# A change to a kernel

A Trainium2 kernel in raw Bass. Each change is traced through the code before it is run; then its result is given, and at the end why.

## The inputs

The reference program's inputs, by name, type and shape:

~~~text
x: float32 [8, 128, 256]
ctx_2048: float32 [8, 128, 256]
L0_attn_Wq: float32 [256, 256]
L0_attn_Wk: float32 [256, 256]
L0_attn_Wv: float32 [256, 256]
L0_attn_Wo: float32 [256, 256]
L0_xattn_ssm_kernel: float32 [16, 256]
L0_xattn_D: float32 [16]
L0_ffn_gate_W_packed: int32 [2048, 128]
L0_ffn_gate_scales: float32 [2048, 8]
L0_ffn_up_W_packed: int32 [2048, 128]
L0_ffn_up_scales: float32 [2048, 8]
L0_ffn_down_W_packed: int32 [256, 1024]
L0_ffn_down_scales: float32 [256, 64]
~~~

## The kernel

This version passes the check below. Parts that the changes do not touch are left out, as marked.

~~~python
from contextlib import ExitStack
import concourse.bass as bass
from concourse import mybir
F32, F16, BF16, I32 = mybir.dt.float32, mybir.dt.float16, mybir.dt.bfloat16, mybir.dt.int32
F8, U8 = mybir.dt.float8e4, mybir.dt.uint8
ACT = mybir.ActivationFunctionType
ALU = mybir.AluOpType
AX = mybir.AxisListType
P = 128
B = 8
D = 256
CHUNKS = D // P
H = 16
DH = D // H
# ... lines 15 to 20 stand in the diff
MLP = 2048
STEPS = MLP // D
UNITS = STEPS * 4
RW = 4
HALF = 512
EPS = 1e-5
SCALE = 1.0 / 128 ** 0.5
NEG = -1.0e30
W_GAIN = 16.0
MAX_GAIN = 8.0
DECODE_GAIN = 2.0 ** 6 * W_GAIN
UP_SCALE = 1.0 / W_GAIN
def build(nc, x_d, ctx_d, wqkv_d, wo_d, ker_d, skip_d, gu_scale_d, down_scale_d, codes_d, out_d):
    scr = nc.dram_tensor("qk_scratch", (2, 2, 2, DH, H, HALF), F16, kind="Internal").ap()
    kscr = nc.dram_tensor("kscr", (H, 384, 2), F16, kind="Internal").ap()
    ctx = ExitStack()
    with ctx:
        def sb(name, shape, dt=F32):
            return ctx.enter_context(nc.sbuf_tensor(name, shape, dt))
        def sem(name):
            return ctx.enter_context(nc.semaphore(name))
        def view(ap, dims, offset=0):
            return bass.AP(ap.tensor, ap.offset + offset, [list(ap.ap[0])] + [list(d) for d in dims])
        X = sb("X", [P, B, D])
        XN = sb("XN", [P, B, D])
        xTh = sb("xTh", [P, CHUNKS, B * P], F16)
        xTl = sb("xTl", [P, CHUNKS, B * P], F16)
        w16 = sb("w16", [P, 2, CHUNKS, 3, D], F16)
        wqkvh, wqkvl = w16[:, 0], w16[:, 1]
        W32 = w16[:, :, :, :, :].rearrange("p a b c d -> p (a b c d)").bitcast(F32).rearrange("p (n w) -> p n w", n=2)
        wo = sb("wo", [P, CHUNKS, D])
        Ys = sb("Ys", [P, H, 2, B, YROW])
        arena = sb("arena", [P, 9728])
        kx = arena[:, 0:3072].rearrange("p (m b h i) -> p m b h i", m=2, b=B, h=H)
# ... lines 55 to 60 stand in the diff
        taps16 = sb("taps16", [H, 384, 2], F16)
        Z = arena[:, 0:4096].rearrange("p (r n) -> p r n", r=2)
        spare = XN[:, :, :].rearrange("p b d -> p (b d)")
        xh32 = xTh[:, :, :].rearrange("p c t -> p (c t)").bitcast(F32)
        xl32 = xTl[:, :, :].rearrange("p c t -> p (c t)").bitcast(F32)
        SOON = 2
        def codes(j):
            return (spare[:, 0:768] if j < SOON else arena[:, 5632 + 768 * (j % 2):6400 + 768 * (j % 2)]).bitcast(I32)
        def scales(j):
            return spare[:, 768:1536] if j < SOON else arena[:, 7168 + 768 * (j % 2):7936 + 768 * (j % 2)]
        def bits(j):
            return (xh32[:, 0:384] if j < SOON else arena[:, 8704:9088]).bitcast(I32)
        def bits2(j):
            return (xl32[:, 0:768] if j < SOON else arena[:, 4608:5376]).bitcast(I32)
        Wa = sb("Wa", [P, 4, 2, 768], F16)
        Wb = sb("Wb", [P, 4, 2, 768], F16)
# ... lines 77 to 80 left out
        QK = sb("QK", [P, 2, 2, H // 2, HALF], F16)
# ... lines 82 to 85 left out
        ih = late[:, 2048:3072].bitcast(F16).rearrange("p (r t) -> p r t", r=IR)
        il = late[:, 3072:4096].bitcast(F16).rearrange("p (r t) -> p r t", r=IR)
# ... lines 88 to 92 left out
        nat = [[(nat_a[:, 4096 * g + 2048 * k:4096 * g + 2048 * k + 2048] if 2 * g + k < 3 else
                 pvs[:, :, :].rearrange("p a b -> p (a b)").bitcast(F16)).rearrange(
# ... lines 95 to 97 left out
        minus = num[0:2, :, :].rearrange("p h d -> p (h d)").bitcast(F16)[:, 0:HALF]
        rec = sb("rec", [P, H])
        o_sb = sb("o_sb", [P, 2, D])
        oT = sb("oT", [P, 2, CHUNKS, P])
        qx = sb("qx", [P, 2, 2 * H, 16])
        R = sb("R", [P, 2, 2 * H, HD])
# ... lines 104 to 112 left out
        mp = sb("mp", [P, 2, 2 * H], F16)
        mT = sb("mT", [2 * H, 2, P], F16)
# ... lines 115 to 117 left out
        identh = sb("identh", [P, P], F16)
# ... lines 119 to 129 left out
        s_toep = [sem(f"s_toep{g}") for g in range(2)]
# ... lines 131 to 145 left out
        s_tap = sem("s_tap")
        s_kscr = sem("s_kscr")
        s_kv = [sem("s_kv0"), sem("s_kv1")]
        s_kvh = sem("s_kvh")
        s_kvl = [sem("s_kvl0"), sem("s_kvl1")]
        s_y, s_ys = [sem(f"s_y{c}") for c in range(2)], [sem(f"s_ys{c}") for c in range(2)]
# ... lines 152 to 173 left out
        s_il_last = sem("s_il_last")
        s_ilv = sem("s_ilv")
        s_fin, s_out = sem("s_fin"), sem("s_out")
        block = ctx.enter_context(nc.Block())
        CONV_EARLY = 8
        EARLY = 4
        DECODE_AHEAD = 7
        WARM = (13, 2, 1)
        ORDER = ([(j, n, g) for g in range(2) for j in range(EARLY) for n in range(2)]
                 + [(j, n, g) for j in range(EARLY, STEPS) for n in range(2) for g in range(2)])
        last_of = {j: u for u, (j, _, _) in enumerate(ORDER)}
        def late_decode(u, at):
            j, rest = divmod(u - at + DECODE_AHEAD, 4)
            return [j] if rest == 0 and EARLY <= j < STEPS else []
        def lo_done(u):
            return (s_ilv, u + 1) if u < 2 * EARLY - 1 else (s_il, u - 2 * EARLY + 2)
        def conv_bank(h, lc):
            return bank[2 + (2 * h + lc) % 4] if h < CONV_EARLY else bank[6 + lc]
        def head_group(g):
            return g % 2, [4 * (g // 2) + j for j in range(4)]
        def load_codes(q, j):
            r = j % 2
            if j == 0:
                q.wait_ge(s_xt, 4)
            if j == SOON:
                for lc in range(2):
                    q.wait_ge(s_y[lc], H)
            before = j - 1 if j < SOON else j - 2
            if before >= 0:
                q.wait_ge(s_w32, 2 * (before + 1))
            q.dma_start(codes(j), codes_d[j]).then_inc(s_code[r], 16)
            q.dma_start(scales(j)[:, 0:512], bass.AP(
                gu_scale_d.tensor, gu_scale_d.offset + j * 8 * 512,
                [[512, 8], [0, 16], [1, 512]])).then_inc(s_code[r], 16)
            q.dma_start(scales(j)[:, 512:768], bass.AP(
                down_scale_d.tensor, down_scale_d.offset + j * 8 * D,
                [[D, 8], [0, 16], [1, D]])).then_inc(s_code[r], 16)
        @block.sync
        def _(sp):
            def load_x(pr, n):
                sp.dma_start(X[:, 2 * pr:2 * pr + 2 * n, :],
                             x_d[2 * pr:2 * pr + 2 * n].rearrange("b t d -> t b d")).then_inc(s_x[pr], 16)
            def load_w(w):
                sp.dma_start(wqkv32[:, :, w, :],
                             wqkv_d[w].rearrange("(c p) n -> p c n", p=P)).then_inc(s_w[w], 16)
            def load_ctx(m):
                sp.dma_start(kx[:, m], ctx_d[m]).then_inc(s_ctx[m], 16)
            def load_skip():
                sp.dma_start(taps[:, :], ker_d).then_inc(s_skip, 16)
# ... lines 223 to 230 stand in the diff
                             bass.AP(kscr.tensor, kscr.offset + 2 + 8 * g * 768,
                                     [[2, P], [768, 8], [1, 2 * D]])).then_inc(s_toep[g], 16)
            def load_wo():
                sp.dma_start(wo[:, :, :], wo_d.rearrange("(c p) n -> p c n", p=P)).then_inc(s_w[3], 16)
            def fill_minus():
                sp.wait_ge(s_const, 2)
                for g in range(2):
                    for par in range(2):
                        sp.dma_start(QK[64 * par + 48:64 * par + 50, g, 1],
                                     view(minus, [[0, H // 2], [1, HALF]])).then_inc(s_minus, 16)
            def store_qk(g, k, m):
                sp.wait_ge(s_qkl, 4 * g + 2 * k + m + 1)
                for part in range(2):
                    sp.dma_start(scr[g, k, part, :, 8 * m:8 * m + 8],
                                 nat[g][k][:, m, part, :]).then_inc(s_scr[2 * g + k], 16)
            def pack_qk(g, k):
                sp.wait_ge(s_scr[2 * g + k], 64)
                for par in range(2):
                    for first, parts, row in ((0, 2, 0), (0, 1, 32)) if k == 0 else ((0, 1, 0), (0, 2, 16)):
                        src = scr[g, k, first:first + parts, :, par::2].rearrange("s d h t -> (s d) h t")
                        rows = 64 * par + row
                        sp.dma_start(QK[rows:rows + 16 * parts, g, k, :, :],
                                     src).then_inc(s_pack[g][k], 16)
            def max_rows(b):
                sp.wait_ge(s_mt, b + 1)
                for par in range(2):
                    rows = 64 * par + 48
                    sp.dma_start(QK[rows:rows + 2, b // 4, 0, :, P * (b % 4):P * (b % 4) + P],
                                 mT[H * par:H * par + H, b % 2, :]).then_inc(s_rows[b % 2], 16)
            def early_codes(j):
                load_codes(sp, j)
# ... lines 262 to 285 left out
            max_rows(0)
            pack_qk(1, 0)
            max_rows(1)
            pack_qk(1, 1)
            early_codes(1)
            max_rows(2)
            load_wo()
            max_rows(3)
            early_codes(2)
            max_rows(4)
            early_codes(3)
            max_rows(5)
            max_rows(6)
# ... lines 299 to 308 stand in the diff
            z = [0]
            def own(ins):
                z[0] += 1
                ins.then_inc(s_zero, 1)
                pool.wait_ge(s_zero, z[0])
            own(g_.memset(ident[:, :], 0.0))
            g_.affine_select(out=ident[:, :], in_=ident[:, :], compare_op=ALU.not_equal, fill=1.0, base=0,
                             pattern=[[-1, P]], channel_multiplier=1).then_inc(s_const, 1)
            own(g_.memset(nhalf[:, :], -0.5))
            own(g_.memset(eps[:, :], EPS))
            g_.memset(minus, -MAX_GAIN).then_inc(s_const, 1)
            def rstds(ln, n0, n):
                if ln == 0:
# ... lines 322 to 333 left out
            rstd_x(0, 2)
            make_ones()
            rstd_x(2, 2)
            rstd_x(4, 4)
            half = [slice(0, 64), slice(64, P)]
            for m, keep, base in ((above, ALU.is_ge, 0), (below, ALU.is_ge, -1)):
                sign = 1 if m is above else -1
                own(g_.memset(m[:, :], 0.0))
                for rows in half:
                    own(g_.affine_select(out=m[rows, :], in_=m[rows, :], compare_op=keep, fill=NEG, base=base,
                                         pattern=[[-sign, 65]], channel_multiplier=sign))
            own(g_.memset(identb[:, :], 0.0))
            g_.affine_select(out=identb[:, :], in_=identb[:, :], compare_op=ALU.not_equal, fill=1.0, base=0,
# ... lines 347 to 361 stand in the diff
            for h in range(KPR):
                products(h)
            own(g_.memset(later[:, :], 1.0))
            g_.affine_select(out=later[:, :], in_=later[:, :], compare_op=ALU.is_gt, fill=0.0, base=0,
                             pattern=[[-1, P]], channel_multiplier=1).then_inc(s_const, 1)
            own(g_.memset(guard[:, :], 0.0))
            own(g_.affine_select(out=guard[:, :], in_=guard[:, :], compare_op=ALU.not_equal, fill=NEG,
                                 base=-(P - 1), pattern=[[0, 1]], channel_multiplier=1))
            own(g_.memset(identh[:, :], 0.0))
            g_.affine_select(out=identh[:, :], in_=identh[:, :], compare_op=ALU.not_equal, fill=1.0, base=0,
                             pattern=[[-1, P]], channel_multiplier=1).then_inc(s_const, 1)
            def max_pieces(b):
                r = b % 2
                pool.wait_ge(s_mhi, b + 1)
                hi = view(mp[:, r], [[16, 2], [4, 2], [1, 4]])
                lo = view(mp[:, r], [[16, 2], [4, 2], [1, 4]], 8)
                by_half = [[4, 2], [8, 2], [1, 4]]
                g_.tensor_tensor(lo, view(ms[:, r], by_half), hi, ALU.subtract).then_inc(s_mch, 1)
            def conv_products(b, lc):
                r = b % 2
                if lc == 0:
# ... lines 383 to 387 left out
                rows, convolved, q = 1024 * lc, YROW * (B * lc + b), 16 * H * lc
                every = [2 * B * YROW, H]
                g_.tensor_tensor(view(Z[:, r], [[64, H], [1, NPAIR], [NSLOT, HD]], rows),
                                 view(Ys[:, 0, 0], [every, [DIAG, NPAIR], [1, HD]], convolved),
                                 view(qx[:, r], [[16, H], [1, NPAIR], [1, HD]], q), ALU.mult).then_inc(s_z, 1)
                g_.tensor_tensor(view(Z[:, r], [[64, H], [1, 3], [NSLOT, HD]], rows + NPAIR),
                                 view(Ys[:, 0, 0], [every, [DIAG - 1, 3], [1, HD]], convolved + DIAG - 1),
                                 view(qx[:, r], [[16, H], [-1, 3], [1, HD]], q + 7), ALU.mult).then_inc(s_z, 1)
# ... lines 396 to 400 left out
                        pool.wait_ge(s_v, B)
                    else:
                        pool.wait_ge(s_ffl, j)
                g_.tensor_tensor(W32[:, nib, :], bits(j)[:, 192 * nib:192 * nib + 192].bitcast(F8),
                                 scales(j), ALU.mult).then_inc(s_w32, 1)
            def act_lo(u):
                pool.wait_ge(s_ih, u + 1)
                if u >= IR:
                    pool.wait_ge(s_down, u - IR + 1)
                g_.tensor_tensor(il[:, u % IR], val[:, u % VR], ih[:, u % IR], ALU.subtract).then_inc(s_il, 1)
            def rstd_cross(b):
                pool.wait_ge(s_veps[1], b + 1)
                rstds(1, b, 1)
# ... lines 414 to 454 stand in the diff
            decode_scale(1, 1)
            max_pieces(5)
            rstd_cross(0)
            conv_products(0, 0)
            decode_scale(2, 0)
            decode_scale(2, 1)
            rstd_cross(1)
            conv_products(0, 1)
            rstd_cross(2)
            conv_products(1, 0)
            max_pieces(6)
            conv_products(1, 1)
            rstd_ffn(0)
# ... lines 468 to 500 left out
        def _(sc):
            s_ = nc.scalar
            def weight_hi(w):
                sc.wait_ge(s_w[w], 16)
                s_.activation(wqkvh[:, :, w, :], wqkv32[:, :, w, :], ACT.Copy).then_inc(s_wh, 1)
            def x_hi(pr):
                sc.wait_ge(s_xt, pr + 1)
                s_.activation(xTh[:, :, 256 * pr:256 * pr + 256].rearrange("p c (b t) -> p b c t", b=2),
                              bank[pr % 2][:, :].rearrange("p (b c t) -> p b c t", b=2, c=2),
                              ACT.Copy).then_inc(s_xth, 1)
            def q_hi(g, n):
                sc.wait_ge(s_qk, 4 * g + n + 1)
                s_.activation(nat[g][n // 2][:, n % 2, 0, :], bank[2 + n][:, :],
                              ACT.Copy).then_inc(s_qkh, 1)
            def v_out(b):
                sc.wait_ge(s_v, b + 1)
                s_.activation(vaug[:, b, :, 0:DH],
                              bank[6 + b % 2][:, 0:D].rearrange("p (h d) -> p h d", h=H),
                              ACT.Copy).then_inc(s_vs, 1)
# ... lines 520 to 526 stand in the diff
                sc.wait_ge(s_y[lc], h + 1)
                s_.activation(view(Ys[:, h, lc], [[YROW, B], [DIAG, NPAIR], [1, HD]]),
                              conv_bank(h, lc)[:, 0:320].rearrange("p (b d m) -> p b d m", b=B, d=NPAIR),
                              ACT.Copy).then_inc(s_ys[lc], 1)
            def wrap_round(g):
                for lc in range(2):
                    sc.wait_ge(s_ys[lc], 4 * g + 4)
                rows = Ys[:, 4 * g, 0]
                every = [YROW, 4 * 2 * B]
                s_.activation(view(rows, [every, [1, 4]], 4 * DIAG + 4), view(rows, [every, [1, 4]], 4 * DIAG),
                              ACT.Copy).then_inc(s_wrap, 1)
                s_.activation(view(rows, [every, [DIAG, 3], [1, 3]], HD),
                              view(rows, [every, [DIAG, 3], [1, 3]], DIAG + 5), ACT.Copy).then_inc(s_wrap, 1)
            def max_hi(b):
                sc.wait_ge(s_ms, b + 1)
                if b >= 2:
                    sc.wait_ge(s_mpt, b - 1)
                s_.activation(view(mp[:, b % 2], [[16, 2], [4, 2], [1, 4]]),
                              view(ms[:, b % 2], [[4, 2], [8, 2], [1, 4]]), ACT.Copy).then_inc(s_mhi, 1)
                exp_max(b)
            def exp_max(b):
                sc.wait_ge(s_ms, b + 1)
                if b >= 4:
                    sc.wait_ge(s_och, 4 * (b - 4) + 1)
                s_.activation(em[:, b % 4, :], ms[:, b % 2], ACT.Exp, scale=-SCALE * MAX_GAIN).then_inc(s_em, 1)
            def probs(b, p):
                n = 2 * b + p
                sc.wait_ge(s_stt, n + 1)
                if n >= 2:
                    sc.wait_ge(s_pv, 2 * (n - 1))
                s_.activation(PT[:, 2 * (n % 2):2 * (n % 2) + 2].rearrange("p g h t -> p g (h t)"), psum[:, 2:4, :],
                              ACT.Exp, scale=SCALE).then_inc(s_exp, 1)
            def pv_out(b):
                sc.wait_ge(s_pv, 4 * b + 4)
                if b >= 2:
                    sc.wait_ge(s_tok, b - 1)
                else:
                    sc.wait_ge(s_scr[3], 64)
                s_.activation(pvs[:, b % 2, :], bank[4 + b % 2][:, :], ACT.Copy).then_inc(s_pvs, 1)
            def w_hi_step(j):
                sc.wait_ge(s_w32, 2 * (j + 1))
                if j == 0:
                    for n in range(3):
                        sc.wait_ge(s_scr[n], 64)
                if j == 2:
                    sc.wait_ge(s_wl, 3)
                if j >= RW:
                    sc.wait_ge(s_down, last_of[j - RW] + 1)
                s_.activation(Wh[j % RW], W32[:, :, :], ACT.Copy, scale=DECODE_GAIN).then_inc(s_ffh, 1)
            def act_hi(u):
                sc.wait_ge(s_act, u + 1)
                if u >= IR:
                    sc.wait_ge(s_down, u - IR + 1)
                s_.activation(ih[:, u % IR], val[:, u % VR], ACT.Copy).then_inc(s_ih, 1)
            def gate_gelu(u):
                if u == 0:
                    sc.wait_ge(s_s, 2 * B)
                    sc.wait_ge(s_stt, 2 * B)
                sc.wait_ge(s_g, u + 1)
                if u >= VR:
                    sc.wait_ge(*lo_done(u - VR))
                s_.activation(val[:, u % VR], bank[2 * (u % 2)][:, :], ACT.Gelu_apprx_tanh,
                              scale=1.0 / W_GAIN).then_inc(s_gel, 1)
            def ln_eps(ln, b):
                sc.wait_ge(s_mv[ln], b + 1)
                s_.activation(veps[:, b:b + 1], mv[:, b, 1:2], ACT.Identity, bias=eps[:, 0:1]).then_inc(s_veps[ln], 1)
            def ln_apply(ln, b):
                sc.wait_ge(s_x1 if ln == 1 else s_x2, b + 1)
                sc.wait_ge(s_rstd[ln], b + 1)
                if ln == 1 and b == 0:
                    sc.wait_ge(s_w32, 2 * SOON)
                s_.activation(XN[:, b, :], X[:, b, :], ACT.Identity, bias=shift[:, b:b + 1],
                              scale=rstd[:, b:b + 1]).then_inc(s_xn[ln], 1)
            def take_heads(b):
                sc.wait_ge(s_ot, b + 1)
                if b >= 2:
                    sc.wait_ge(s_proj, b - 1)
                s_.activation(oT[:, b % 2], bank[7][:, 0:D].rearrange("p (c t) -> p c t", c=2),
                              ACT.Copy).then_inc(s_ott, 1)
            def take_out(b):
                sc.wait_ge(s_proj, b + 1)
                s_.activation(X[:, b, :], bank[7][:, 0:D], ACT.Copy).then_inc(s_x1, 1)
            def take_max(b):
                sc.wait_ge(s_mpt, b + 1)
                if b >= 2:
                    sc.wait_ge(s_rows[b % 2], 32 * (b // 2))
                s_.activation(mT[:, b % 2, :], bank[7][0:2 * H, 0:P],
                              ACT.Copy).then_inc(s_mt, 1)
            def take_query(b):
                sc.wait_ge(s_qt, b + 1)
                if b >= 2:
                    sc.wait_ge(s_z, 4 * (b - 2) + 4)
                s_.activation(view(qx[:, b % 2], [[16, 2 * H], [HD, 2], [1, HD]]),
                              view(bank[6][:, :], [[HD, 2 * H], [0, 2], [1, HD]]),
                              ACT.Copy).then_inc(s_qx, 1)
            def take_ffn(b):
                sc.wait_ge(s_yt, b + 1)
                s_.activation(xTh[:, :, P * b:P * b + P],
                              bank[7][:, 0:D].rearrange("p (c t) -> p c t", c=2),
                              ACT.Copy).then_inc(s_yth, 1)
            def decode_hi(j):
                w_hi_step(j)
            weight_hi(0)
            x_hi(0)
            weight_hi(1)
            weight_hi(2)
            x_hi(1)
            q_hi(0, 0)
            q_hi(0, 1)
            q_hi(0, 2)
# ... lines 637 to 689 stand in the diff
            max_hi(1)
            conv_out(10, 1)
# ... lines 692 to 698 stand in the diff
            conv_out(12, 1)
# ... lines 700 to 707 stand in the diff
            conv_out(14, 1)
            probs(1, 0)
            max_hi(3)
            conv_out(15, 0)
            conv_out(15, 1)
            wrap_round(3)
            probs(1, 1)
            take_max(2)
            pv_out(0)
            pv_out(1)
            max_hi(4)
            take_max(3)
            probs(2, 0)
# ... lines 721 to 817 left out
            act_hi(5)
            take_ffn(5)
            ln_apply(2, 6)
            ln_eps(2, 7)
            take_ffn(6)
            ln_apply(2, 7)
            gate_gelu(7)
            take_ffn(7)
            act_hi(6)
            for u in range(2 * EARLY, UNITS):
                gate_gelu(u)
                act_hi(u - 1)
# ... lines 830 to 835 stand in the diff
            def ln_stats(ln, b):
                v_.bn_stats(out=stats[:, b, :], in_=X[:, b, :]).then_inc(s_st[ln], 1)
                ve.wait_ge(s_st[ln], b + 1)
                v_.bn_aggr(out=mv[:, b, :], in_=stats[:, b, :]).then_inc(s_mv[ln], 1)
            def stats_x(b):
                if b in (0, 2, 4):
                    ve.wait_ge(s_x[b // 2], 16)
                ln_stats(0, b)
            def apply_x(b):
                ln_apply(0, b, 2 * (b // 2) + 2 if b < 4 else B)
            def ln_apply(ln, b, n):
                ve.wait_ge(s_rstd[ln], n)
                v_.tensor_scalar(XN[:, b, :], X[:, b, :], mv[:, b, 0:1], rstd[:, b:b + 1],
                                 ALU.subtract, ALU.mult).then_inc(s_xn[ln], 1)
            def x_lo(pr):
                ve.wait_ge(s_xth, pr + 1)
                v_.tensor_tensor(xTl[:, :, 256 * pr:256 * pr + 256].rearrange("p c (b t) -> p b c t", b=2),
                                 bank[pr % 2][:, :].rearrange("p (b c t) -> p b c t", b=2, c=2),
                                 xTh[:, :, 256 * pr:256 * pr + 256].rearrange("p c (b t) -> p b c t", b=2),
                                 ALU.subtract).then_inc(s_xtl, 1)
            def weight_lo(w):
                ve.wait_ge(s_wh, w + 1)
                v_.tensor_tensor(wqkvl[:, :, w, :], wqkv32[:, :, w, :], wqkvh[:, :, w, :],
                                 ALU.subtract).then_inc(s_wl, 1)
            def q_lo(g, n):
                ve.wait_ge(s_qkh, 4 * g + n + 1)
                v_.tensor_tensor(nat[g][n // 2][:, n % 2, 1, :], bank[2 + n][:, :],
                                 nat[g][n // 2][:, n % 2, 0, :], ALU.subtract).then_inc(s_qkl, 1)
# ... lines 864 to 886 stand in the diff
                    ve.wait_ge(s_mch, b - 1)
                ve.wait_ge(s_s, n + 1)
                v_.tensor_reduce(mx[:, b % 2, 8 * p:8 * p + 8],
                                 psum[:, 0:2, :].rearrange("p g (h t) -> p (g h) t", h=4),
                                 AX.X, ALU.max).then_inc(s_max, 1)
                if p == 1:
                    ve.wait_ge(s_max, n + 1)
                    if b == 0:
                        ve.wait_ge(s_const, 6)
                    if b >= 2:
                        ve.wait_ge(s_em, b - 1)
                    v_.tensor_scalar(ms[:, b % 2], mx[:, b % 2], guard[:, 0:1], 1.0 / MAX_GAIN,
                                     ALU.max, ALU.mult).then_inc(s_ms, 1)
            def normalise(b):
                ve.wait_ge(s_suf, b + 1)
                ve.wait_ge(s_em, b + 1)
                v_.tensor_tensor(tail[:, :, :], bank[6][:, 0:272].rearrange("p (h d) -> p h d", h=H),
                                 view(em[:, b % 4, :], [[1, H], [0, DH + 1]]), ALU.mult).then_inc(s_och, 1)
# ... lines 905 to 907 left out
                v_.tensor_tensor(view(attended, [[32, H], [1, DH + 1]]), tail[:, :, :],
                                 view(attended, [[32, H], [1, DH + 1]]), ALU.add).then_inc(s_och, 1)
                ve.wait_ge(s_och, 4 * b + 2)
                v_.reciprocal(rec[:, :], view(attended, [[32, H]], DH)).then_inc(s_och, 1)
                ve.wait_ge(s_och, 4 * b + 3)
                v_.tensor_tensor(o_sb[:, b % 2, :].rearrange("p (h d) -> p h d", h=H),
                                 view(attended, [[32, H], [1, DH]]),
                                 view(rec[:, :], [[1, H], [0, DH]]), ALU.mult).then_inc(s_och, 1)
            def codes_split(j):
# ... lines 917 to 920 left out
                v_.tensor_copy(out=t[:, 192:384].bitcast(U8),
                               in_=view(codes(j).bitcast(U8), [[4, 768]], 0)).then_inc(s_bits, 1)
                ve.wait_ge(s_bits, 5 * j + 1)
                v_.tensor_scalar(t[:, 384:576], t[:, 192:384], 0x07070707, 2, ALU.bitwise_and,
                                 ALU.logical_shift_left).then_inc(s_bits, 1)
                v_.tensor_scalar(t[:, 576:768], t[:, 192:384], 2, 0x1C1C1C1C, ALU.logical_shift_right,
                                 ALU.bitwise_and).then_inc(s_bits, 1)
            def codes_join(j):
                t = bits2(j)
                v_.tensor_scalar(t[:, 0:192], t[:, 192:384], 4, None,
# ... lines 931 to 934 left out
                v_.scalar_tensor_tensor(out=bits(j), in0=t[:, 0:384], scalar=-0x7F7F7F80, in1=t[:, 384:768],
                                        op0=ALU.bitwise_and, op1=ALU.bitwise_or).then_inc(s_bits, 1)
            def w_lo(j):
                ve.wait_ge(s_ffh, j + 1)
                v_.scalar_tensor_tensor(out=Wl[j % RW].rearrange("p a b -> p (a b)"),
                                        in0=W32[:, :, :].rearrange("p a b -> p (a b)"), scalar=DECODE_GAIN,
                                        in1=Wh[j % RW].rearrange("p a b -> p (a b)"),
                                        op0=ALU.mult, op1=ALU.subtract).then_inc(s_ffl, 1)
            def sum_slots(b, half):
# ... lines 944 to 946 left out
                v_.tensor_reduce(R[:, b % 2, H * half:H * half + H],
                                 view(Z[:, b % 2], [[NSLOT, H * HD], [1, NSLOT]], 1024 * half),
                                 AX.X, ALU.add).then_inc(s_r, 1)
            def gate_up(u):
                ve.wait_ge(s_gel, u + 1)
                ve.wait_ge(s_u, u + 1)
                v_.scalar_tensor_tensor(out=val[:, u % VR], in0=bank[2 * (u % 2) + 1][:, :], scalar=UP_SCALE,
                                        in1=val[:, u % VR], op0=ALU.mult, op1=ALU.mult).then_inc(s_act, 1)
            def act_lo(u):
# ... lines 956 to 958 left out
                v_.tensor_tensor(il[:, u % IR], val[:, u % VR], ih[:, u % IR], ALU.subtract).then_inc(s_ilv, 1)
            def stats_ffn(b):
                ve.wait_ge(s_rt, b + 1)
                v_.tensor_tensor(X[:, b, :], X[:, b, :], bank[6][:, 0:D], ALU.add).then_inc(s_x2, 1)
# ... lines 963 to 967 left out
            def ffn_lo(b):
                ve.wait_ge(s_yth, b + 1)
                v_.tensor_tensor(xTl[:, :, P * b:P * b + P],
                                 bank[7][:, 0:D].rearrange("p (c t) -> p c t", c=2),
                                 xTh[:, :, P * b:P * b + P], ALU.subtract).then_inc(s_ytl, 1)
# ... lines 973 to 988 left out
            weight_lo(1)
            stats_x(6)
            stats_x(7)
            products(0)
            x_lo(1)
            weight_lo(2)
            apply_x(4)
            q_lo(0, 0)
            apply_x(5)
            apply_x(6)
            apply_x(7)
            q_lo(0, 1)
# ... lines 1001 to 1050 stand in the diff
            decode_codes(1)
            pair_max(4, 1)
            normalise(0)
            pair_max(5, 0)
            normalise(1)
            pair_max(5, 1)
            stats_cross(0)
            decode_codes(2)
            w_lo(1)
            stats_cross(1)
            pair_max(6, 0)
            normalise(2)
            sum_slots(0, 0)
# ... lines 1064 to 1135 left out
            v_.tensor_tensor(il[:, (UNITS - 1) % IR], val[:, (UNITS - 1) % VR], ih[:, (UNITS - 1) % IR],
                             ALU.subtract).then_inc(s_il_last, 1)
            for b in range(B):
                if b in (0, 4, 6):
                    ve.wait_ge(s_down, UNITS - 1 + b // 4 + b // 6)
                v_.scalar_tensor_tensor(out=XN[:, b, :], in0=bank[4 + b // 2][:, D * (b % 2):D * (b % 2) + D],
                                        scalar=1.0 / W_GAIN, in1=X[:, b, :],
                                        op0=ALU.mult, op1=ALU.add).then_inc(s_fin, 1)
        @block.tensor
        def _(pe):
            t_ = nc.tensor
            mmul = t_.matmul
            pe.wait_ge(s_const, 1)
            def keep_busy(n):
                for i in range(n):
                    mmul(bank[6 + i % 2][:, 256:256 + P], ident[:, :], ident[:, :], start=True, stop=True)
            def transpose_x(pr):
                if pr < 2:
                    keep_busy(WARM[pr])
                for b in (2 * pr, 2 * pr + 1):
# ... lines 1156 to 1158 left out
                    for c in range(2):
                        last = t_.transpose(bank[pr % 2][:, 256 * (b % 2) + P * c:256 * (b % 2) + P * c + P],
                                            XN[:, b, P * c:P * c + P], ident[:, :])
                last.then_inc(s_xt, 1)
            def three(out, ah, al, bh, bl, chunks):
                n = 0
                for c in chunks:
                    for a, w in ((ah, bh), (ah, bl), (al, bh)):
                        ins = mmul(out, a(c), w(c), start=(n == 0), stop=(n == 3 * len(chunks) - 1))
# ... lines 1168 to 1188 left out
            def project_v(b):
# ... lines 1190 to 1194 left out
                three(bank[6 + b % 2][:, 0:D],
                      lambda c: xTh[:, c, P * b:P * b + P], lambda c: xTl[:, c, P * b:P * b + P],
                      lambda c: wqkvh[:, c, 2, :], lambda c: wqkvl[:, c, 2, :], range(2)).then_inc(s_v, 1)
            reader = {6: (s_vs, B), 7: (s_vs, B)}
            def take(n, last_reader, count):
                pe.wait_ge(*reader[n])
                reader[n] = (last_reader, count)
            def convolve(h, lc):
                if h == 0 and lc == 0:
                    pe.wait_ge(s_qkl, 8)
                if h >= CONV_EARLY:
                    take(6 + lc, s_ys[lc], h + 1)
                elif h >= 2:
                    pe.wait_ge(s_ys[lc], h - 1)
# ... lines 1209 to 1226 stand in the diff
            half = [slice(0, 64), slice(64, P)]
            def fill_masked(banks, transposed):
                dark, first = (half[1], 0) if transposed else (half[0], 64)
                for par in range(2):
                    rows = half[par]
                    mmul(view(banks[par][dark, :], [[P, 4], [1, 64]], first), identb[rows, rows],
                         view(above[rows, :], [[0, 4], [0, 64]], 64), start=True, stop=True, skip_group_check=True)
            def quadrants(banks, transposed, rows_used, b, p):
                mine, other = (1, 0) if transposed else (0, 1)
                batch = P * (b % 4)
                for j in range(4):
                    pair = 4 * p + j
                    for c in range(2):
                        first, n = (64 * c, P - 64 * c) if transposed else (0, 64 + 64 * c)
                        for par in range(2):
                            rows = slice(64 * par, 64 * par + rows_used)
                            mmul(banks[par][half[c], P * j + first:P * j + first + n],
# ... lines 1244 to 1247 left out
                for c in range(2):
                    for par in range(2):
                        rows = half[par]
                        last = mmul(view(banks[par][half[c], :], [[P, 4], [1, 64]], 64 * c), identb[rows, rows],
                                    view(m[rows, :], [[0, 4], [1, 64]], cut), start=False, stop=True,
# ... lines 1253 to 1263 left out
            def scores_t(b, p):
                n = 2 * b + p
                if n == 0:
                    for lc in range(2):
                        pe.wait_ge(s_ys[lc], CONV_EARLY)
# ... lines 1269 to 1273 left out
            def attend(b, g):
# ... lines 1275 to 1282 left out
                for j in range(4):
                    last = mmul(bank[4 + b % 2][32 * j:32 * j + DH + 1, P * g:P * g + P], vaug[:, b, 4 * g + j, :],
# ... lines 1285 to 1302 left out
            def down(u):
# ... lines 1304 to 1315 left out
                for tt in range(4):
                    b = 4 * g + tt
                    out = bank[4 + b // 2][:, D * (b % 2):D * (b % 2) + D]
                    t = slice(P * tt, P * tt + P)
                    for n, (a, w) in enumerate(((ih, Wh), (ih, Wl), (il, Wh))):
                        last = mmul(out, a[:, u % IR, t], w[j % RW][:, nib, 512:768],
# ... lines 1322 to 1349 left out
            def turn_max(b):
                take(7, s_mt, b + 1)
                pe.wait_ge(s_mch, b + 1)
                mmul(bank[7][0:2 * H, 0:P], mp[:, b % 2, :], identh[:, :], start=True, stop=True).then_inc(s_mpt, 1)
            def turn_query(b):
                take(6, s_qx, b + 1)
                pe.wait_ge(s_xn[1], b + 1)
                for c in range(2):
                    last = t_.transpose(bank[6][:, P * c:P * c + P], XN[:, b, P * c:P * c + P], ident[:, :])
                last.then_inc(s_qt, 1)
            def turn_values(b):
# ... lines 1361 to 1366 left out
                mmul(bank[6][:, 0:272], later[:, :], vaug[:, b, :, :],
                     start=True, stop=True).then_inc(s_suf, 1)
            def project_out(b):
# ... lines 1370 to 1373 left out
                mmul(bank[7][:, 0:D], ident[:, :], X[:, b, :], start=True, stop=False)
                for c in range(2):
                    last = mmul(bank[7][:, 0:D], oT[:, b % 2, c, :], wo[:, c, :], start=False, stop=(c == 1))
                last.then_inc(s_proj, 1)
            def turn_ffn(b):
                take(7, s_ytl, b + 1)
                pe.wait_ge(s_xn[2], b + 1)
                for c in range(2):
                    last = t_.transpose(bank[7][:, P * c:P * c + P], XN[:, b, c::2], ident[:, :])
# ... lines 1383 to 1578 left out
def kernel(x, ctx_2048, L0_attn_Wq, L0_attn_Wk, L0_attn_Wv, L0_attn_Wo, L0_xattn_ssm_kernel, L0_xattn_D,
# ... lines 1580 to 1586 left out
    def regroup(a, axis):
        a = arr(a)
        a = np.moveaxis(a, axis, 0)
        a = a.reshape(2, 4, 2, DH, D).transpose(0, 2, 1, 3, 4).reshape(D, D)
        return np.moveaxis(a, 0, axis)
    keys = arr(ctx_2048).transpose(2, 0, 1).reshape(2, P, B, H, HD)[:, ::-1]
    keys = np.concatenate([keys, keys[..., :4]], axis=-1)
    def dims_first(a):
        return arr(a).reshape(D, 2, H // 2, DH).transpose(0, 1, 3, 2).reshape(D, D)
# ... lines 1596 to 1602 left out
    down_codes = arr(L0_ffn_down_W_packed).T.reshape(STEPS, P, D)
# ... lines 1604 to 1606 left out
    down_scale = arr(L0_ffn_down_scales).T
# ... lines 1608 to 1611 left out
    for name, a in named:
        a = np.ascontiguousarray(a)
        arrays[f"in_{name}"] = a
        args.append(nc.dram_tensor(f"in_{name}", a.shape, mybir.dt.from_np(a.dtype), kind="ExternalInput").ap())
    out = nc.dram_tensor("out", (B, P, D), F32, kind="ExternalOutput").ap()
# ... lines 1617 to 1619 left out
~~~

## The check

Each version is built for the chip and then run in the instruction-level simulator with its race detector on. The run must end, and the outputs must be finite and agree with the reference within bounds. A version can fail by a data race, a semaphore race, a deadlock, NaN or inf, wrong values, a read of memory that it has not written, or a refusal by the build. The simulator fills memory that was never written with NaN and refuses most reads of bytes that still belong to an earlier tile.

## Change 1, to the kernel above

~~~diff
--- before.py
+++ after.py
@@ -15,6 +15,7 @@
 HD = 8
 NPAIR = 5
 NUNIQ = 36
+WIDE = 16
 NSLOT = 8
 DIAG = 11
 YROW = 52
@@ -55,6 +56,7 @@
         KVR = 4
         KV = arena[:, 3072:5632].bitcast(F16).rearrange("p (r m s n) -> p r m s n", r=KVR, m=2, s=2)
         T = arena[:, 5632:9728].bitcast(F16).rearrange("p (h l s) -> p h l s", h=H, s=2)
+        T32 = arena[:, 5632:9728].rearrange("p (h l) -> p h l", h=H)
         KPR = 2
         kvp = sb("kvp", [P, KPR, 2, 320])
         taps = sb("taps", [H, 384])
@@ -223,8 +225,8 @@
                 sp.dma_start(skip[:, :], bass.AP(skip_d.tensor, skip_d.offset,
                                                  [[1, H], [1, 1]])).then_inc(s_skip, 16)
             def store_taps():
-                sp.wait_ge(s_tap, 3)
-                sp.dma_start(kscr, taps16[:, :, :]).then_inc(s_kscr, 16)
+                sp.wait_ge(s_tap, 1)
+                sp.dma_start(kscr, taps[:, :].bitcast(F16).rearrange("p (l s) -> p l s", s=2)).then_inc(s_kscr, 16)
             def load_toeplitz(g):
                 sp.wait_ge(s_kscr, 16)
                 sp.dma_start(T[:, 8 * g:8 * g + 8, :, :].rearrange("p h l s -> p h (l s)"),
@@ -299,10 +301,10 @@
             max_rows(7)
             for j in range(EARLY, STEPS):
                 load_codes(sp, j)
-            for b in range(0, B, 2):
-                sp.wait_ge(s_fin, b + 2)
-                sp.dma_start(out_d[b:b + 2].rearrange("b t d -> t b d"), XN[:, b:b + 2, :]).then_inc(s_out, 16)
-            sp.wait_ge(s_out, 16 * B // 2)
+            for b, n in ((0, 2), (2, 2), (4, 2), (6, 1)):
+                sp.wait_ge(s_fin, b + n)
+                sp.dma_start(out_d[b:b + n].rearrange("b t d -> t b d"), XN[:, b:b + n, :]).then_inc(s_out, 16)
+            sp.wait_ge(s_out, 16 * 5)
         @block.gpsimd
         def _(pool):
             g_ = nc.gpsimd
@@ -347,15 +349,17 @@
                              pattern=[[-1, P]], channel_multiplier=1).then_inc(s_const, 1)
             def products(h):
                 m = 1
-                if h >= KPR:
-                    pool.wait_ge(s_kvl[1], h - KPR + 1)
+                if h >= KPR + WIDE:
+                    pool.wait_ge(s_kvl[1], h - KPR - WIDE + 1)
+                elif h >= KPR:
+                    pool.wait_ge(s_y[1], h - KPR + 1)
                 a = kx[:, m, :, h, :]
                 g_.tensor_tensor(
                     view(kvp[:, h % KPR, m, :], [[40, B], [8, NPAIR], [1, HD]]),
                     view(a, [[12 * H, B], [0, NPAIR], [1, HD]]),
                     view(a, [[12 * H, B], [1, NPAIR], [1, HD]]), ALU.mult).then_inc(s_kv[1], 1)
             def kv_lo(h):
-                pool.wait_ge(s_kvh, h + 1)
+                pool.wait_ge(s_kvh, h - WIDE + 1)
                 g_.tensor_tensor(KV[:, h % KVR, 1, 1, :], kvp[:, h % KPR, 1, :], KV[:, h % KVR, 1, 0, :],
                                  ALU.subtract).then_inc(s_kvl[1], 1)
             pool.wait_ge(s_ctx[1], 16)
@@ -414,41 +418,25 @@
             def rstd_ffn(b):
                 pool.wait_ge(s_veps[2], b + 1)
                 rstds(2, b, 1)
-            kv_lo(0)
             products(2)
-            kv_lo(1)
             products(3)
-            kv_lo(2)
             products(4)
-            kv_lo(3)
             products(5)
-            kv_lo(4)
             products(6)
-            kv_lo(5)
             products(7)
-            kv_lo(6)
             products(8)
-            kv_lo(7)
             products(9)
-            kv_lo(8)
             products(10)
-            kv_lo(9)
             products(11)
-            kv_lo(10)
             products(12)
             max_pieces(0)
-            kv_lo(11)
             products(13)
             max_pieces(1)
             decode_scale(0, 0)
-            kv_lo(12)
-            kv_lo(13)
             products(14)
             products(15)
             decode_scale(0, 1)
             max_pieces(2)
-            kv_lo(14)
-            kv_lo(15)
             max_pieces(3)
             max_pieces(4)
             decode_scale(1, 0)
@@ -520,7 +508,7 @@
             def kv_hi(h):
                 for m in range(2):
                     sc.wait_ge(s_kv[m], h + 1)
-                    if h >= KVR:
+                    if h >= KVR + WIDE:
                         sc.wait_ge(s_y[m], h - KVR + 1)
                 s_.activation(KV[:, h % KVR, :, 0, :], kvp[:, h % KPR, :, :], ACT.Copy).then_inc(s_kvh, 1)
             def conv_out(h, lc):
@@ -637,53 +625,40 @@
             x_hi(2)
             x_hi(3)
             v_out(0)
-            kv_hi(0)
             q_hi(0, 3)
             q_hi(1, 0)
-            kv_hi(1)
             q_hi(1, 1)
-            kv_hi(2)
             v_out(1)
             q_hi(1, 2)
             q_hi(1, 3)
             v_out(2)
-            kv_hi(3)
             v_out(3)
             v_out(4)
             conv_out(0, 0)
-            kv_hi(4)
             conv_out(0, 1)
             conv_out(1, 0)
-            kv_hi(5)
             conv_out(1, 1)
             conv_out(2, 0)
-            kv_hi(6)
             v_out(5)
             conv_out(2, 1)
-            kv_hi(7)
             conv_out(3, 0)
             conv_out(3, 1)
             wrap_round(0)
             conv_out(4, 0)
-            kv_hi(8)
             conv_out(4, 1)
             v_out(6)
             conv_out(5, 0)
             v_out(7)
             conv_out(5, 1)
-            kv_hi(9)
             conv_out(6, 0)
             conv_out(6, 1)
             conv_out(7, 0)
-            kv_hi(10)
             conv_out(7, 1)
             wrap_round(1)
             max_hi(0)
             conv_out(8, 0)
             conv_out(8, 1)
-            kv_hi(11)
             take_max(0)
-            kv_hi(12)
             conv_out(9, 0)
             conv_out(9, 1)
             conv_out(10, 0)
@@ -692,7 +667,6 @@
             conv_out(11, 0)
             conv_out(11, 1)
             wrap_round(2)
-            kv_hi(13)
             take_max(1)
             probs(0, 0)
             conv_out(12, 0)
@@ -700,8 +674,6 @@
             probs(0, 1)
             max_hi(2)
             conv_out(13, 0)
-            kv_hi(14)
-            kv_hi(15)
             conv_out(13, 1)
             decode_hi(0)
             conv_out(14, 0)
@@ -830,6 +802,8 @@
                 for j in late_decode(u, 3):
                     w_hi_step(j)
             act_hi(UNITS - 1)
+            sc.wait_ge(s_fin, B)
+            sc.dma_start(out_d[B - 1], XN[:, B - 1, :]).then_inc(s_out, 16)
         @block.vector
         def _(ve):
             v_ = nc.vector
@@ -864,23 +838,22 @@
             def products(h):
                 if h == 0:
                     ve.wait_ge(s_ctx[0], 16)
-                if h >= KPR:
-                    ve.wait_ge(s_kvl[0], h - KPR + 1)
+                if h >= KPR + WIDE:
+                    ve.wait_ge(s_kvl[0], h - KPR - WIDE + 1)
+                elif h >= KPR:
+                    for lc in range(2):
+                        ve.wait_ge(s_y[lc], h - KPR + 1)
                 a = kx[:, 0, :, h, :]
                 v_.tensor_tensor(view(kvp[:, h % KPR, 0, :], [[40, B], [8, NPAIR], [1, HD]]),
                                  view(a, [[12 * H, B], [0, NPAIR], [1, HD]]),
                                  view(a, [[12 * H, B], [1, NPAIR], [1, HD]]), ALU.mult).then_inc(s_kv[0], 1)
             def kv_lo(h):
-                ve.wait_ge(s_kvh, h + 1)
+                ve.wait_ge(s_kvh, h - WIDE + 1)
                 v_.tensor_tensor(KV[:, h % KVR, 0, 1, :], kvp[:, h % KPR, 0, :], KV[:, h % KVR, 0, 0, :],
                                  ALU.subtract).then_inc(s_kvl[0], 1)
             def split_taps():
                 ve.wait_ge(s_skip, 32)
                 v_.tensor_tensor(taps[:, 128:129], taps[:, 128:129], skip[:, :], ALU.add).then_inc(s_tap, 1)
-                ve.wait_ge(s_tap, 1)
-                v_.tensor_copy(out=taps16[:, :, 0], in_=taps[:, :]).then_inc(s_tap, 1)
-                ve.wait_ge(s_tap, 2)
-                v_.tensor_tensor(taps16[:, :, 1], taps[:, :], taps16[:, :, 0], ALU.subtract).then_inc(s_tap, 1)
             def pair_max(b, p):
                 n = 2 * b + p
                 if p == 0 and b >= 2:
@@ -1001,50 +974,34 @@
             x_lo(2)
             x_lo(3)
             q_lo(0, 2)
-            kv_lo(0)
             products(1)
             q_lo(0, 3)
             products(2)
-            kv_lo(1)
             q_lo(1, 0)
             q_lo(1, 1)
-            kv_lo(2)
             q_lo(1, 2)
             products(3)
             q_lo(1, 3)
             products(4)
-            kv_lo(3)
             products(5)
-            kv_lo(4)
             products(6)
-            kv_lo(5)
             products(7)
-            kv_lo(6)
             products(8)
-            kv_lo(7)
             products(9)
-            kv_lo(8)
             pair_max(0, 0)
             products(10)
-            kv_lo(9)
             pair_max(0, 1)
             products(11)
             pair_max(1, 0)
-            kv_lo(10)
             products(12)
-            kv_lo(11)
             pair_max(1, 1)
             products(13)
             decode_codes(0)
-            kv_lo(12)
             pair_max(2, 0)
             products(14)
-            kv_lo(13)
             pair_max(2, 1)
             products(15)
             pair_max(3, 0)
-            kv_lo(14)
-            kv_lo(15)
             pair_max(3, 1)
             w_lo(0)
             pair_max(4, 0)
@@ -1209,18 +1166,28 @@
                 out = view(conv_bank(h, lc)[:, 0:320], [[40, B], [1, NUNIQ]])
                 def kv(m, r):
                     return view(KV[:, h % KVR, m, r, :], [[40, B], [1, NUNIQ]])
+                def wide(m):
+                    return view(kvp[:, h % KPR, m, :], [[40, B], [1, NUNIQ]])
+                if lc == 0 and h % 8 == 0:
+                    pe.wait_ge(s_toep[h // 8], 16)
+                if h < WIDE:
+                    pe.wait_ge(s_kv[0], h + 1)
+                    if lc == 0:
+                        mmul(out, T32[:, h, 0:P], wide(0), start=True, stop=True).then_inc(s_y[0], 1)
+                    else:
+                        mmul(out, T32[:, h, P:2 * P], wide(0), start=True, stop=False)
+                        pe.wait_ge(s_kv[1], h + 1)
+                        mmul(out, T32[:, h, 0:P], wide(1), start=False, stop=True).then_inc(s_y[1], 1)
+                    return
+                pe.wait_ge(s_kvl[0], h - WIDE + 1)
                 if lc == 0:
-                    if h % 8 == 0:
-                        pe.wait_ge(s_toep[h // 8], 16)
-                    pe.wait_ge(s_kvl[0], h + 1)
                     for n, (s, r) in enumerate(((0, 0), (1, 0), (0, 1))):
                         last = mmul(out, T[:, h, 0:P, s], kv(0, r), start=(n == 0), stop=(n == 2))
                     last.then_inc(s_y[0], 1)
                 else:
-                    pe.wait_ge(s_kvl[0], h + 1)
                     for n, (s, r) in enumerate(((0, 0), (1, 0), (0, 1))):
                         mmul(out, T[:, h, P:2 * P, s], kv(0, r), start=(n == 0), stop=False)
-                    pe.wait_ge(s_kvl[1], h + 1)
+                    pe.wait_ge(s_kvl[1], h - WIDE + 1)
                     for n, (s, r) in enumerate(((0, 0), (1, 0), (0, 1))):
                         last = mmul(out, T[:, h, 0:P, s], kv(1, r), start=False, stop=(n == 2))
                     last.then_inc(s_y[1], 1)
~~~

### Trace

1. The diff in order.
 - `WIDE = 16`: a new constant.
 - `T32`: a new F32 view of `arena[:, 5632:9728]`, the bytes of `T`.
 - `store_taps`: waits `s_tap` 1 instead of 3 and stores `taps` bitcast to F16 into `kscr`.
 - Output on sync: pairs for batches 0 to 5, then batch 6 alone; final wait `s_out` 80.
 - Pool `products`/`kv_lo`: slot wait becomes `s_y[1]` for heads 2 to 15; the `kv_lo` threshold is shifted.
 - Pool call list: every `kv_lo` call leaves.
 - `kv_hi`: threshold changed; all its calls leave the ACT list.
 - ACT tail: a DMA of batch 7 after `s_fin` B.
 - Vector `products`: waits both `s_y` for heads 2 to 15; `kv_lo` is shifted and its calls leave; `split_taps` loses two compute instructions and two waits.
 - `convolve`: for `h < WIDE`, fp32 matmuls from `T32` and `kvp`.

2. `T32` and taps. `arena[:, 5632:9728]` is 4096 fp32, or 16 heads x 256. A `kscr` row is 768 F16, which is 384 fp32. `load_toeplitz` starts at F16 offset `2 + 8 * g * 768` with steps `[[2, P], [768, 8], [1, 2 * D]]`, so partition p, head h, lag l receives F16 elements 2+2p+2l and the next one, which is fp32 tap 1+p+l. The largest is 1+127+255 = 383, inside the row. Bytes are copied F16 to F16 with no cast, so the fp32 pattern survives. `taps16` is no longer needed by this path.

3. Is `taps` complete when stored? `split_taps` waits `s_skip` 32 (both loads), adds skip into column 128 and increments `s_tap` to 1. `store_taps` waits for exactly that, and no later writer of `taps` is printed. Closed.

4. Output. Sync issues 4 DMAs and ACT issues 1; 5 x 16 = 80 = `16 * 5`. Only the full total is awaited, so partial counts from several DMAs cannot satisfy it early; the Trainium skill's DMA page says that only the full increment means that all data has landed. ACT waits `s_fin` 8 before reading `XN[:, 7, :]`, and sync waits 2, 4, 6, 7. Batches 0 to 7 are each covered once. Closed.

5. Fp32 operands in `convolve`. `wide(m)` reads `kvp[:, h % 2, m, :]` as 8 x 36 = 288 columns, below 512. `products` writes 8 x 5 x 8 = 320 columns, all of them, so nothing unwritten is read. Both operands are F32, as in `project_out`, where `wo` and `X` are F32. The second matmul for `lc == 1` has `start=False` into the same columns as the first. Closed.

6. Who guards the `kvp` slots? Slot h % 2, m = 0 is read by `convolve(h, 0)` and `convolve(h, 1)`; m = 1 by `convolve(h, 1)` only. Vector at head 2 waits both `s_y` >= 1; Pool waits `s_y[1]` >= 1. At head 9 both wait for 8, at head 15 for 14. The `s_y[1]` increment sits on the last matmul of `convolve(h, 1)`, behind every matmul that reads the slot. No write-over-read race here.

7. Do these new waits fit the issue order? Before the change, vector `products(2)` waited `s_kvl[0]` >= 1, which `kv_lo(0)`, earlier on that same list, supplied. Now it waits `s_y[0]` >= 1 and `s_y[1]` >= 1, supplied by PE. The vector list in the new version reads:
 `q_lo(0, 2)`, `products(1)`, `q_lo(0, 3)`, `products(2)`, `q_lo(1, 0)`, `q_lo(1, 1)`, `q_lo(1, 2)`, `products(3)`, `q_lo(1, 3)`, `products(4)`.
 With `q_lo(0, 0)` and `q_lo(0, 1)` earlier, `s_qkl` stands at 4 when vector reaches `products(2)`.

8. What must happen for `s_y[0]` to become 1? The printed increments are in `convolve`, and `conv_out` counts them as h+1, so the first is `convolve(0, 0)`. Its head, unchanged by the diff, is
 `if h == 0 and lc == 0: pe.wait_ge(s_qkl, 8)`.
 Eight requires `q_lo` for both groups: `store_qk` expects `4 * g + 2 * k + m + 1`, so each `q_lo` gives one. The four `q_lo(1, n)` all stand behind `products(2)` on the vector queue.

9. Can the wait be passed another way? The condition in `products` is `if h >= KPR + WIDE` (2 >= 18, false), then `elif h >= KPR` (2 >= 2, true), so the `s_y` waits are really taken. `s_qkl` has no other printed increment, and `s_y` starts at zero. Vector instructions and waits are issued in program order from one stream, so `q_lo(1, 0)` cannot pass a blocked wait. The PE wait has a reason too: `conv_bank(0, 0)` is `bank[2]`, which `q_lo(1, 0)` still has to read. The cycle is:
 - vector `products(2)` waits for `s_y[0]` 1, from `convolve(0, 0)`;
 - PE `convolve(0, 0)` waits for `s_qkl` 8, from `q_lo(1, 3)`;
 - `q_lo(1, 3)` stands behind `products(2)` on vector.
 It holds on every schedule, since no timing moves an instruction between the queue positions. Even were `products(2)` passed, `products(3)` would wait for count 2 before `q_lo(1, 3)`.

10. The other engines. Pool `products(2)` waits for `s_y[1]` 1 and stalls with it. ACT runs through `q_hi` and `v_out` as far as its inputs go and stalls at the latest at `conv_out(0, 0)`, on `s_y[0]` 1. Sync waits for `s_qkl` values above 4 in `store_qk(1, ...)`. None of them supplies a missing `q_lo`.

11. Remaining places. Bank reuse in `convolve` keeps its waits for h >= 2: on `s_ys` up to h = 7, through `take` from h = 8. `codes(j)` for j = 2 waits `s_y[lc]` H before overwriting `T32`'s bytes, which covers the fp32 readers. Whether `conv_products` in its left-out lines waits on `s_kvl`, which now never rises, cannot be told; it would be later than step 9 in any case.

12. Weighing. The taps path, the output split, the fp32 operands and the slot guards all close. The cycle between vector `products(2)` and PE `convolve(0, 0)` is certain, comes early, before any head is convolved, and no race was found ahead of it. The forecast is that the run stops with vector, PE, Pool, ACT and sync waiting for ever.

Verdict before the run: it deadlocks (chance of passing: 2 in 100).

### Result

The version produced NaN or inf.

~~~text
NonfiniteError: taps has 134 nan elements, 1.0904947916666665%
~~~

## Trying a fix

The message counts NaN in `taps`: 134 of 12288 elements is 1.0905 percent, and 12288 is 16 x 384 x 2, its F16 view. `store_taps` bitcasts fp32 `taps` to F16; halves whose exponent bits are all ones then read as NaN, though the taps may be finite. Step 2 followed bytes, not this dtype. The changed DMA set it off. `kscr` and both its DMAs must therefore be F32.

Steps 7 to 9 name a second fault. Two slots make `products(2)` wait for `convolve(0, 0)`, ahead of the needed `q_lo`. The idle `KV` bytes hold four more fp32 slots. Six slots require `s_y` only at `h - 5`, which the old `kv_hi(h - 2)` already required, so no list needs reordering. `s_vs` 1 retains the old order behind `v_out(0)`.

~~~diff
--- before.py
+++ after.py
@@ -34,5 +34,5 @@
 def build(nc, x_d, ctx_d, wqkv_d, wo_d, ker_d, skip_d, gu_scale_d, down_scale_d, codes_d, out_d):
     scr = nc.dram_tensor("qk_scratch", (2, 2, 2, DH, H, HALF), F16, kind="Internal").ap()
-    kscr = nc.dram_tensor("kscr", (H, 384, 2), F16, kind="Internal").ap()
+    kscr = nc.dram_tensor("kscr", (H, 384), F32, kind="Internal").ap()
     ctx = ExitStack()
     with ctx:
@@ -60,4 +60,8 @@
         KPR = 2
         kvp = sb("kvp", [P, KPR, 2, 320])
+        KV32 = arena[:, 3072:5632].rearrange("p (r m n) -> p r m n", r=KVR, m=2)
+        def kvslot(h, m):
+            r = h % (KPR + KVR)
+            return kvp[:, r, m, :] if r < KPR else KV32[:, r - KPR, m, :]
         taps = sb("taps", [H, 384])
         taps16 = sb("taps16", [H, 384, 2], F16)
@@ -227,10 +231,10 @@
             def store_taps():
                 sp.wait_ge(s_tap, 1)
-                sp.dma_start(kscr, taps[:, :].bitcast(F16).rearrange("p (l s) -> p l s", s=2)).then_inc(s_kscr, 16)
+                sp.dma_start(kscr, taps[:, :]).then_inc(s_kscr, 16)
             def load_toeplitz(g):
                 sp.wait_ge(s_kscr, 16)
-                sp.dma_start(T[:, 8 * g:8 * g + 8, :, :].rearrange("p h l s -> p h (l s)"),
-                             bass.AP(kscr.tensor, kscr.offset + 2 + 8 * g * 768,
-                                     [[2, P], [768, 8], [1, 2 * D]])).then_inc(s_toep[g], 16)
+                sp.dma_start(T32[:, 8 * g:8 * g + 8, :],
+                             bass.AP(kscr.tensor, kscr.offset + 1 + 8 * g * 384,
+                                     [[1, P], [384, 8], [1, D]])).then_inc(s_toep[g], 16)
             def load_wo():
                 sp.dma_start(wo[:, :, :], wo_d.rearrange("(c p) n -> p c n", p=P)).then_inc(s_w[3], 16)
@@ -352,9 +356,11 @@
                 if h >= KPR + WIDE:
                     pool.wait_ge(s_kvl[1], h - KPR - WIDE + 1)
-                elif h >= KPR:
-                    pool.wait_ge(s_y[1], h - KPR + 1)
+                elif h >= KPR + KVR:
+                    pool.wait_ge(s_y[1], h - KPR - KVR + 1)
+                elif h == KPR:
+                    pool.wait_ge(s_vs, 1)
                 a = kx[:, m, :, h, :]
                 g_.tensor_tensor(
-                    view(kvp[:, h % KPR, m, :], [[40, B], [8, NPAIR], [1, HD]]),
+                    view(kvslot(h, m), [[40, B], [8, NPAIR], [1, HD]]),
                     view(a, [[12 * H, B], [0, NPAIR], [1, HD]]),
                     view(a, [[12 * H, B], [1, NPAIR], [1, HD]]), ALU.mult).then_inc(s_kv[1], 1)
@@ -841,9 +847,11 @@
                 if h >= KPR + WIDE:
                     ve.wait_ge(s_kvl[0], h - KPR - WIDE + 1)
-                elif h >= KPR:
+                elif h >= KPR + KVR:
                     for lc in range(2):
-                        ve.wait_ge(s_y[lc], h - KPR + 1)
+                        ve.wait_ge(s_y[lc], h - KPR - KVR + 1)
+                elif h == KPR:
+                    ve.wait_ge(s_vs, 1)
                 a = kx[:, 0, :, h, :]
-                v_.tensor_tensor(view(kvp[:, h % KPR, 0, :], [[40, B], [8, NPAIR], [1, HD]]),
+                v_.tensor_tensor(view(kvslot(h, 0), [[40, B], [8, NPAIR], [1, HD]]),
                                  view(a, [[12 * H, B], [0, NPAIR], [1, HD]]),
                                  view(a, [[12 * H, B], [1, NPAIR], [1, HD]]), ALU.mult).then_inc(s_kv[0], 1)
@@ -1168,5 +1176,5 @@
                     return view(KV[:, h % KVR, m, r, :], [[40, B], [1, NUNIQ]])
                 def wide(m):
-                    return view(kvp[:, h % KPR, m, :], [[40, B], [1, NUNIQ]])
+                    return view(kvslot(h, m), [[40, B], [1, NUNIQ]])
                 if lc == 0 and h % 8 == 0:
                     pe.wait_ge(s_toep[h // 8], 16)
~~~

The DMAs now carry fp32 as fp32, with tap index 1+p+l unchanged and at most 383. Heads 2 to 5 wait for no convolution; head 6 follows `q_lo(1, 3)`, so the cycle is gone. Six slots add no SBUF: four times 640 floats fill exactly 3072 to 5632. A left-out wait on `s_kvl` or a left-out user of those bytes remains the main risk, which leaves passing likely but not sure. Chance of passing: 77 in 100.

The patched version passed the check.

The pass confirms the patch as a whole; it was not run on a chip. For the taps it only quiets the check: the same tap bytes arrive as before, under their own dtype. The slot hunks remove the cycle by the printed order, but no run showed it or tested them alone. "must therefore be F32" is too strong: an integer view, untried, has no NaN. A half whose exponent bits are all ones reads as NaN only if its fraction is not zero; with a zero fraction it reads as inf. The wait on `s_vs` adds order whose need no printed line shows. With `WIDE` below 16, the split path would lack its F16 pairs.

## Why change 1 failed

The deciding rule is the checker's, read from the message: a DMA source is tested for finiteness in the dtype of its view. Before the change the store sent `taps16`, whose high and low parts are F16 numbers in their own right, so the F16 view was a true one.

A chip takes no harm from the changed view: the F16 route copied the same bits, with equal dtypes on both sides, and `T32` restored them.

On a chip. Only the checker objects to this; by the code and the pages no harm to the result on a chip follows (not run).

The trace in hindsight. Step 2 stopped short at "Bytes are copied F16 to F16 with no cast, so the fp32 pattern survives". That holds for the bytes; what a finiteness check sees through an F16 view was not asked. `taps = sb("taps", [H, 384])` beside `.bitcast(F16)` gave the clue. Step 12's forecast that the run stops in the deadlock is therefore false: the store waits only for `s_tap` 1, and the run reached it first. The statement in step 12 that the taps path closes is false for this check too.

The cycle of steps 7 to 9 still follows from the printed order, but no run showed it. The patched version lacks it: vector first waits on `s_y` at `products(6)`, which stands behind `q_lo(1, 3)`. Its pass also answers step 11: no left-out wait on `s_kvl` blocks the run.

To carry over. When a DMA carries data under a float view that is not the data's own dtype, check under this simulator whether the elements of that view can read as NaN or inf, even if the bytes arrive intact. A certain deadlock does not settle the result: a fault that some queue can still reach before every queue stalls is reported instead.
